# A change to a kernel

A Trainium2 kernel in raw Bass. Each change is traced through the code before it is run; then its result is given, and at the end why.

## The inputs

From the reference program:

~~~python
kernel_name = 'mk_adj_resnorm_d2_adj_r2_afcbfd'
_drawn_inputs = setup_inputs
def setup_inputs(seed: int=0):
    np.random.seed(seed)
    _w = jnp.asarray
    def _rec_inputs():
        import jax
        import jax.numpy as jnp
        _gk = jax.random.key(seed)
        x = -0.0002928 + 1 * jax.random.normal(jax.random.fold_in(_gk, 1), (8, 1024, 128), jnp.float32)
        _a = jax.random.bernoulli(jax.random.fold_in(_gk, 2), 0.0078125, (8, 1024, 1024))
        _a = jnp.logical_or(_a, jnp.swapaxes(_a, -1, -2))
        _a = jnp.logical_or(_a, jnp.eye(1024, dtype=bool))
        adj = _a.astype(jnp.int32)
        return (x, adj)
    x, adj = _rec_inputs()
    def _L0_gnn_setup():
        import jax, jax.numpy as jnp
        import numpy as np
        UNITS = 128
        NUM_HEADS = 8
        HEAD_DIM = UNITS // NUM_HEADS
        B, N = (8, 1024)
        key = jax.random.key(seed)
        ks = jax.random.split(key, 7)
        node_features = jax.random.normal(ks[0], (B, N, UNITS), dtype=jnp.float32)
        adjacency_matrix = jax.random.randint(ks[1], (B, N, N), 0, 2, dtype=jnp.int32)
        s = 1.0 / np.sqrt(UNITS)
        Wq = jax.random.normal(ks[2], (UNITS, UNITS), dtype=jnp.float32) * s
        Wk = jax.random.normal(ks[3], (UNITS, UNITS), dtype=jnp.float32) * s
        Wv = jax.random.normal(ks[4], (UNITS, UNITS), dtype=jnp.float32) * s
        Wo = jax.random.normal(ks[5], (UNITS, UNITS), dtype=jnp.float32) * s
        bo = jnp.zeros((UNITS,), dtype=jnp.float32)
        return {'node_features': node_features, 'adjacency_matrix': adjacency_matrix, 'Wq': Wq, 'Wk': Wk, 'Wv': Wv, 'Wo': Wo, 'bo': bo}
    _L0_gnn_all = _L0_gnn_setup()
    _L0_gnn_in = {k: v for k, v in _L0_gnn_all.items() if k in ('Wq', 'Wk', 'Wv', 'Wo', 'bo')}
    del _L0_gnn_all
    def _L1_gnn_setup():
        import jax, jax.numpy as jnp
        import numpy as np
        B, S, DIN, DOUT = (8, 1024, 128, 128)
        ALPHA = 0.2
        NEG = -9000000000000000.0
        key = jax.random.key(seed)
        k1, k2, k3, k4 = jax.random.split(key, 4)
        x = jax.random.normal(k1, (B, S, DIN), dtype=jnp.float32)
        adj = jax.random.randint(k2, (B, S, S), 0, 2, dtype=jnp.int32)
        limW = float(np.sqrt(6.0 / (DIN + DOUT)))
        lima = float(np.sqrt(6.0 / (2 * DOUT + 1)))
        W = jax.random.uniform(k3, (DOUT, DIN), jnp.float32, -limW, limW)
        a = jax.random.uniform(k4, (1, 2 * DOUT), jnp.float32, -lima, lima)
        return {'x': x, 'adj': adj, 'W': W, 'a': a}
    _L1_gnn_all = _L1_gnn_setup()
    _L1_gnn_in = {k: v for k, v in _L1_gnn_all.items() if k in ('W', 'a')}
    del _L1_gnn_all
    return {'x': x, 'adj': adj, 'L0_gnn_Wq': _L0_gnn_in['Wq'], 'L0_gnn_Wk': _L0_gnn_in['Wk'], 'L0_gnn_Wv': _L0_gnn_in['Wv'], 'L0_gnn_Wo': _L0_gnn_in['Wo'], 'L0_gnn_bo': _L0_gnn_in['bo'], 'L1_gnn_W': _L1_gnn_in['W'], 'L1_gnn_a': _L1_gnn_in['a']}
def setup_inputs(seed=0):
    import zlib
    import numpy as np
    out = dict(_drawn_inputs(seed))
    spreads = {'L0_gnn_bo': (0.0, 0.1)}
    factors = {}
    for name, (base, spread) in spreads.items():
        noise = np.random.default_rng([zlib.crc32(name.encode()), seed]).standard_normal(out[name].shape)
        drawn = base * np.exp(spread * noise) if base else spread * noise
        out[name] = jnp.asarray(drawn.astype(out[name].dtype))
    for name, factor in factors.items():
        out[name] = (out[name] * factor).astype(out[name].dtype)
    return out
~~~

## The kernel

This version passes the check below. Parts that the changes do not touch are left out, as marked.

~~~python
from contextlib import ExitStack
import concourse.bass as bass
from concourse import mybir
ALU = mybir.AluOpType
ACT = mybir.ActivationFunctionType
F32 = mybir.dt.float32
BF16 = mybir.dt.bfloat16
I32 = mybir.dt.int32
AX_X = mybir.AxisListType.X
EPS = 1e-5
ALPHA = 0.2
BIG = 2.0 ** 30
FLOOR = -1.0e8
NEG_STEP = 4
KPART = (0, 0, 1, 1, 0, 2)
QPART = (0, 1, 0, 1, 2, 0)
BLOCKS = len(KPART)
UNITS = 64
MASKED_BY = ("ssss" "sssm" "ssss" "ssss"
             "ssmm" "msms" "ssmm" "mssm"
             "sssm" "smsm" "sssm" "ssmm"
             "mssm" "ssdm" "mssm" "sssm")
SP_AT = {
# ... lines 24 to 29 left out
PE_AT = {
    0: [("out0", -2)], 3: [("out7", -2)], 6: [("out4", -2)], 7: [("ctx1", -1)], 9: [("out6", -2)], 10: [("out3", -2)],
    11: [("ctx0", -1)], 14: [("out1", -2), ("ctxT", -1)], 15: [("out2", -2)], 17: [("wo", -1), ("out5", -2)],
    19: [("q", 1)], 22: [("k", 1)], 27: [("x1T", -1)], 30: [("cc", 1)], 32: [("h0", -1)], 35: [("fi", -1)],
    39: [("h1", -1)], 62: [("v0", 1)], 63: [("v1", 1)],
}
ACT_AT = {
    2: [("mask1", 0)], 4: [("acc1", -1)], 8: [("mask2", 0)], 12: [("mask3", 0)], 14: [("ctxT", -1)],
    15: [("mask4", 0)], 17: [("mask5", 0)], 19: [("q", 1), ("mask6", 0)], 22: [("k", 1)], 24: [("mask7", 0)],
    26: [("x1T", -1)], 30: [("cc", 1)], 32: [("h0", -1)], 35: [("fi", -1)], 36: [("acc0", 0)], 39: [("h1", -1)],
    40: [("exp0", -1)], 45: [("exp1", -1)], 48: [("exp2", -1)], 52: [("exp3", -1)], 54: [("exp4", -1)],
    60: [("exp5", -1)], 62: [("v0", 1), ("exp6", -1), ("exp7", -1)], 63: [("v1", 1), ("mask0", 1)],
}
POOL_AT = {
    6: [("pow1", -1)], 17: [("pow3", -2)], 22: [("pow2", -2), ("hsum", -1)], 51: [("residual", 0)],
}
DVE_AT = {
    1: [("out7", -2)], 5: [("out4", -2)], 7: [("ctx1", -1)], 9: [("out6", -2), ("out3", -2)], 10: [("ctx0", -1)],
    12: [("out1", -2)], 14: [("out2", -2)], 16: [("wo", -1), ("out5", -2), ("stats1", -1)], 17: [("aggr1", -1)],
    18: [("stats3", -2), ("q0", 1)], 20: [("q1", 1)], 21: [("k0", 1), ("norm1", -1)], 25: [("aggr3", -2)],
    26: [("stats2", -2)], 27: [("cc", 1)], 31: [("k1", 1)], 32: [("xsum", 1)], 34: [("aggr2", -2), ("h0", -1)],
    35: [("atts0", -1)], 38: [("atts1", -1)], 42: [("atts2", -1)], 45: [("atts3", -1)],
    46: [("atts4", -1), ("h1", -1)], 54: [("atts5", -1)], 56: [("atts6", -1), ("norm2", -2)], 58: [("atts7", -1)],
    59: [("norm3", -2)], 62: [("out0", -1)],
}
CONTEXT_AFTER = 8
TILED = ("...." "t..." "t..." ".t.."
# ... lines 57 to 59 left out
K_RUNS = ((0, 3), (3, 2), (5, 1))
Q_COPIES = ((0, 1, 2), (3, 4), (5,))
OFFSET_BITS = -70
EXPONENT = 40.0
FARTHEST = 60.0
def jobs_at(table, b, pos, batches):
    return [(name, b + off) for name, off in table.get(pos, []) if 0 <= b + off < batches]
def context_at(b, pos, batches):
    me, n = (b, pos - CONTEXT_AFTER) if pos >= CONTEXT_AFTER else (b - 1, pos + UNITS - CONTEXT_AFTER)
    return (me, n // 4) if n % 4 == 0 and 0 <= me < batches else None
def ring_plan(batches):
    uses = []
    for b in range(-1, batches + 2):
        for pos in range(UNITS):
            if 0 <= b < batches:
                uses.append(("unit", b, pos))
            uses += [(name, me, 0) for name, me in jobs_at(PE_AT, b, pos, batches)
                     if not (me == batches - 1 and name[:3] == "out")]
    slot = {use: i % 3 for i, use in enumerate(uses)}
    holder = {use: uses[i - 3] if i >= 3 else None for i, use in enumerate(uses)}
    return slot, holder, uses[-3:]
def masked_count(b, u):
    return b * (UNITS - MASKED_BY.count("m")) + u + 1 - MASKED_BY[:u + 1].count("m")
def build_fast(nc, sems, needed, x, xT, adjT, Wq, Wk, Wv, Wo, bo, W, a, out):
    B, N, D = x.shape
    H = 8
    HD = D // H
    T = N // 128
    HALF = N // 2
    HG = 4
    NG = H // HG
    QUADS = NG * T
    QW = N // 4
    SCALE = 1.0 / float(HD) ** 0.5
    KROWS = BLOCKS * HD
    SROWS = KROWS + 1
    HW = D + 3
    VW = 32
    NORM_WEIGHT = 0.5078125
    TINY = 2.0 ** OFFSET_BITS
    X1_NORM = 1.001 * float(D) ** 0.5
    HIGHEST = X1_NORM * ((1.0 - ALPHA) ** 2 + 1.0) ** 0.5
    WIDEST = X1_NORM * ((1.0 - ALPHA) ** 2 + (1.0 + ALPHA) ** 2) ** 0.5
    STACK_DMAS = 5
    SUMS = 2 * VW + 1
    RAW = 2
    slot, holder, last_uses = ring_plan(B)
    with ExitStack() as ctx:
        def sb(name, shape, dt):
            return ctx.enter_context(nc.sbuf_tensor(name, shape, dt))
        def sem(name):
            return sems.enter_context(nc.semaphore(name))
        slots = [ctx.enter_context(nc.psum_tensor(f"slot{i}", [128, N], F32)) for i in range(3)]
        acc = ctx.enter_context(nc.psum_tensor("acc", [128, N], F32))
        ident = sb("ident", [128, 128], F32)
        ones = sb("ones", [128, 128], F32)
        same = sb("same", [128, 128], BF16)
        headsum = sb("headsum", [128, VW], BF16)
        wq = sb("wq", [D, D], F32)
# ... lines 119 to 137 left out
        raw = [sb(f"raw{i}", [128, N], I32) for i in range(RAW)]
        masks = [sb(f"mask{i}", [128, T, N], BF16) for i in range(2)]
        qst = sb("qst", [SROWS, H, N], BF16)
        kst = sb("kst", [SROWS, H, N], BF16)
        vst = [sb(f"vst{i}", [128, T, H, HD + 1], F32) for i in range(2)]
        weights = sb("weights", [128, 3 * HG, N], F32)
# ... lines 144 to 163 left out
        hsum = sb("hsum", [SUMS, D], F32)
        hrest = ones[0:SUMS]
        hparts = sb("hparts", [SUMS, D + 1], BF16)
        pick = sb("pick", [SUMS, 128], BF16)
# ... lines 168 to 183 left out
        q_scratch = nc.dram_tensor("q_scratch", [H, BLOCKS, HD, N], BF16, kind="Internal").ap()
        k_scratch = nc.dram_tensor("k_scratch", [H, 3, HD, N], BF16, kind="Internal").ap()
        flag_scratch = nc.dram_tensor("flag_scratch", [1, 128], I32, kind="Internal").ap()
        shift_scratch = nc.dram_tensor("shift_scratch", [H, N], BF16, kind="Internal").ap()
        PSUM_JOBS = ["q", "k", "cc", "v0", "v1", "ctx0", "ctx1", "ctxT", "wo", "x1T", "h0", "h1", "fi",
# ... lines 189 to 232 left out
        dve_step = sem("dve_step")
        pool_step = sem("pool_step")
        def slot_of(name, me, u=0):
            return slots[slot[name, me, u]]
        def free_for(name, me, u=0):
            was = holder[name, me, u]
            if was is None:
                return exp_done, 0
            return released(*was)
        def released(job, b, n):
            if job != "unit":
                return taken[job], b + 1
            if MASKED_BY[n] == "d":
                return masked, masked_count(b, n)
            return exp_done, b * UNITS + n + 1
        def attention_of(me, k):
            if me == B - 1:
                return [*slots, acc][k // 2][:, k % 2 * HALF:k % 2 * HALF + D + 1]
            return slot_of(f"out{k}", me)[:, 0:D + 1]
        def buffer(b, n):
            return (b * QUADS + n) % 3
# ... lines 254 to 256 left out
        def _(sp):
            def load_xT(b):
                if b > 0:
                    for name in ("q", "k", "v0", "v1"):
                        sp.wait_ge(full[name], b)
                    sp.wait_ge(xsum_made, b)
                sp.dma_start(xT_sb[:], xT[b]).then_inc(xT_in, 16)
            def load_x(b):
                if b > 0:
                    sp.wait_ge(taken["wo"], b)
                sp.dma_start(x_sb[:], x[b].rearrange("(t p) d -> p t d", p=128)).then_inc(x_in, 16)
            def load_raw(b, t):
                if b * T + t >= RAW:
                    sp.wait_ge(masks_made, b * T + t - RAW + 1)
                sp.dma_start(raw[t % RAW][:], adjT[b, t * 128:(t + 1) * 128, :]).then_inc(raw_in[t % RAW], 16)
            def send_parts(b, s):
                if b > 0:
                    for g in range(NG):
                        sp.wait_ge(stack_in[g], b * 16 * STACK_DMAS)
                sp.wait_ge(parts_made, 2 * b + s + 1)
                for i in range(3):
                    for to in [q_scratch[:, r] for r in Q_COPIES[i]] if s == 0 else [k_scratch[:, i]]:
                        sp.dma_start(to, parts[s][i]).then_inc(parts_out[s], 16)
            def send_shift(b):
                if b > 0:
                    for g in range(NG):
                        sp.wait_ge(stack_in[g], b * 16 * STACK_DMAS)
                sp.wait_ge(taken["cc"], b + 1)
                sp.dma_start(shift_scratch, negshift[:]).then_inc(shift_out, 16)
            def load_stack(b, g, what):
                if b > 0:
                    sp.wait_ge(full["unit"], (b - 1) * UNITS + (g + 1) * UNITS // NG)
                heads = slice(g * HG, (g + 1) * HG)
                if what == "q":
                    sp.wait_ge(parts_out[0], (b + 1) * 96)
                    sp.dma_start(qst[0:KROWS, heads], q_scratch[heads].rearrange("h i d n -> (i d) h n")).then_inc(stack_in[g], 16)
                elif what == "k":
                    sp.wait_ge(parts_out[1], (b + 1) * 48)
                    for r, n in K_RUNS:
                        sp.dma_start(kst[r * HD:(r + n) * HD, heads],
                                     k_scratch[heads, 0:n].rearrange("h i d n -> (i d) h n")).then_inc(stack_in[g], 16)
                else:
                    sp.wait_ge(shift_out, (b + 1) * 16)
                    sp.dma_start(qst[KROWS:SROWS, heads], shift_scratch[heads].rearrange("(o h) n -> o h n", o=1)).then_inc(stack_in[g], 16)
            def store(b, k):
                sp.wait_ge(y_made[k], b + 1)
                tt = slice(4 * k, 4 * k + 4)
                sp.dma_start(out[b].rearrange("(t p) d -> p t d", p=128)[:, tt], x1[b % 2][:, tt]).then_inc(out_done[b % 2], 16)
            def job(name, me):
# ... lines 306 to 319 left out
            def send_flags():
                sp.wait_ge(too_far_made, 1)
                sp.dma_start(flag_scratch.rearrange("o h -> h o"), too_far[:]).then_inc(flags_out, 16)
                sp.wait_ge(flags_out, 16)
                sp.dma_start(too_far_row[:], flag_scratch).then_inc(flags_in, 16)
# ... lines 325 to 328 left out
                with nc.allow_non_contiguous_dma(reason="a is 256 numbers"):
                    sp.dma_start(dst[:], src).then_inc(consts_in, 16)
            for t in range(RAW):
                load_raw(0, t)
            sp.dma_start(bo_all[:], bo_row.to_broadcast([128, D])).then_inc(bo_in, 16)
            for b in range(-1, B + 2):
                for pos in range(UNITS):
                    for name, me in jobs_at(SP_AT, b, pos, B):
                        if not (b == -1 and name in ("xT", "raw0", "raw1")):
                            job(name, me)
                    if b == B - 1 and pos == UNITS - 1:
                        send_flags()
            for i in range(2):
                sp.wait_ge(out_done[i], 32 * len(range(i, B, 2)))
        @block.tensor
        def _(pe):
            kw = dict(start=True, stop=True)
            def unit(b, u):
                n, i = divmod(u, HG)
                g, t = divmod(n, T)
                h = g * HG + i
                ps = slot_of("unit", b, u)
                if b == 0 and u == 0:
                    pe.wait_ge(consts_made, 2)
                if u % (UNITS // NG) == 0:
                    pe.wait_ge(stack_in[g], (b + 1) * 16 * STACK_DMAS)
                pe.wait_ge(*free_for("unit", b, u))
                by_pe = MASKED_BY[u] == "m"
                if by_pe:
                    pe.wait_ge(masks_made, b * T + t + 1)
                if TILED[u] == "t":
                    for c in range(2):
                        cols = slice(c * HALF, (c + 1) * HALF)
                        for i in range(4):
                            rows = slice(VW * i, VW * (i + 1))
                            keys = slice(t * 128 + VW * i, t * 128 + VW * (i + 1))
                            mm = pe.matmul(ps[rows, cols], kst[:, h, keys], qst[:, h, cols], start=True, stop=not by_pe)
                    for c in range(2 if by_pe else 0):
                        cols = slice(c * HALF, (c + 1) * HALF)
                        for i in range(4):
                            rows = slice(VW * i, VW * (i + 1))
                            mm = pe.matmul(ps[rows, cols], same[:, rows], masks[b % 2][:, t, cols], start=False, stop=True)
                else:
                    for c in range(2):
                        cols = slice(c * HALF, (c + 1) * HALF)
                        mm = pe.matmul(ps[:, cols], kst[:, h, t * 128:(t + 1) * 128], qst[:, h, cols], start=True, stop=not by_pe)
                    for c in range(2 if by_pe else 0):
                        cols = slice(c * HALF, (c + 1) * HALF)
                        mm = pe.matmul(ps[:, cols], same[:], masks[b % 2][:, t, cols], start=False, stop=True)
                mm.then_inc(full["unit"], 1)
            def context(b, n):
                g, t = divmod(n, T)
                by = MASKED_BY[HG * n:HG * n + HG]
                if "m" in by:
                    pe.wait_ge(exp_done, b * UNITS + HG * n + by.rindex("m") + 1)
                if by != "mmmm":
                    pe.wait_ge(masked, masked_count(b, HG * n + HG - 1))
                if t == 0:
                    pe.wait_ge(acc_read, b * NG + g)
                    pe.wait_ge(taken["v0"], b + 1)
                    pe.wait_ge(taken["v1"], b + 1)
                    if b == 0 and g == 0:
                        pe.wait_ge(unorm_made, 1)
                for c in range(2):
                    cols = slice(c * HALF, (c + 1) * HALF)
                    for i in range(HG):
                        mm = pe.matmul(acc[VW * i:VW * i + HD + 1, cols], vst[b % 2][:, t, g * HG + i],
                                       weights[:, HG * buffer(b, n) + i, cols], start=(t == 0), stop=(t == T - 1))
                mm.then_inc(contexts_done, 1)
            def att_of(j, k):
                return atts[:, k // 2, j, k % 2 * 128:k % 2 * 128 + 128]
            begun = []
            def last_outs(me):
                pe.wait_ge(acc_read, B * NG)
                for use in last_uses:
                    pe.wait_ge(*released(*use))
                for j in range(T):
                    pe.wait_ge(atts_made, me * T + j + 1)
                    for k in range(T):
                        pe.matmul(attention_of(me, k), att_of(j, k), hst[:, j, 0:D + 1], start=(j == 0), stop=False)
                pe.wait_ge(hsum_split, me + 1)
                for k in range(T):
                    pe.matmul(attention_of(me, k), pick[:], hparts[:], start=False, stop=True).then_inc(full[f"out{k}"], 1)
            def job(name, me):
                if name[:3] == "out":
                    if me == B - 1:
                        if not begun:
                            begun.append(name)
                            last_outs(me)
                        return
                    k = int(name[3])
                    pe.wait_ge(*free_for(name, me))
                    pe.wait_ge(atts_made, (me + 1) * T)
                    pe.wait_ge(hsum_split, me + 1)
                    to = attention_of(me, k)
                    for j in range(T):
                        pe.matmul(to, att_of(j, k), hst[:, j, 0:D + 1], start=(j == 0), stop=False)
                    pe.matmul(to, pick[:], hparts[:], start=False, stop=True).then_inc(full[name], 1)
                    return
                ps = slot_of(name, me)
                pe.wait_ge(*free_for(name, me))
                if name in ("q", "k"):
                    pe.wait_ge(xT_in, (me + 1) * 16)
                    if me == 0:
                        pe.wait_ge(wqk_in, 32)
                    for c in range(2):
                        cols = slice(c * HALF, (c + 1) * HALF)
                        mm = pe.matmul(ps[:, cols], (wq if name == "q" else wk)[:], xT_sb[:, cols], **kw)
                elif name == "cc":
                    pe.wait_ge(squares_made, 2 * me + 2)
                    for s in range(2):
                        for c in range(2):
                            cols = slice(c * HALF, (c + 1) * HALF)
                            mm = pe.matmul(ps[VW * s:VW * (s + 1), cols], headsum[:], squares[s][:, cols], **kw)
                elif name in ("v0", "v1"):
                    pe.wait_ge(xT_in, (me + 1) * 16)
                    if me == 0:
                        pe.wait_ge(consts_in, 64)
                    for t in range(4):
                        u = 4 * int(name[1]) + t
                        mm = pe.matmul(ps[:, t * 128:(t + 1) * 128], xT_sb[:, u * 128:(u + 1) * 128], wv[:], **kw)
                    if name == "v1":
                        pe.wait_ge(xsum_made, me + 1)
                        if me == 0:
                            pe.wait_ge(consts_made, 2)
                        for g in range(NG):
                            mm = pe.matmul(ps[:, HALF + g:HALF + g + 1], wvpad[:, g].rearrange("p h w -> p (h w)"),
                                           xsum[:], **kw)
                elif name in ("ctx0", "ctx1"):
                    pe.wait_ge(acc_read, me * NG + NG)
                    for t in range(4):
                        for g in range(NG):
                            u = 4 * int(name[3]) + t
                            mm = pe.transpose(ps[:, (t * NG + g) * 128:(t * NG + g + 1) * 128],
                                              ctxT[g][:, u * 128:(u + 1) * 128], ident[:])
                elif name == "ctxT":
                    for t in range(T):
                        if t % 4 == 0:
                            pe.wait_ge(taken[f"ctx{t // 4}"], me + 1)
                        mm = pe.transpose(ps[:, t * 128:(t + 1) * 128], ctxn[:, t], ident[:])
                elif name == "wo":
                    pe.wait_ge(taken["ctxT"], me + 1)
                    for t in range(T):
                        mm = pe.matmul(ps[:, t * 128:(t + 1) * 128], ctxnT[:, t * 128:(t + 1) * 128], wo[:], **kw)
                elif name == "x1T":
                    pe.wait_ge(x1_made, me + 1)
                    for t in range(T):
                        mm = pe.transpose(ps[:, t * 128:(t + 1) * 128], x1[me % 2][:, t], ident[:])
                elif name in ("h0", "h1"):
                    pe.wait_ge(taken["x1T"], me + 1)
                    for t in range(4):
                        u = 4 * int(name[1]) + t
                        at = t // 2 * HALF + t % 2 * (D + 2)
                        mm = pe.matmul(ps[:, at:at + D + 2], x1T[:, u * 128:(u + 1) * 128], wh[:], **kw)
                    if name == "h1":
                        at = HALF + 2 * (D + 2)
                        mm = pe.matmul(ps[0:SUMS, at:at + D], x1sum[:].to_broadcast([D, SUMS]), wh[:, 0:D], **kw)
                elif name == "fi":
                    pe.wait_ge(taken["x1T"], me + 1)
                    for c in range(2):
                        cols = slice(c * HALF, (c + 1) * HALF)
                        mm = pe.matmul(ps[:, cols], uwide[:], x1T[:, cols], **kw)
                mm.then_inc(full[name], 1)
            def fold_second_layer():
                pe.wait_ge(consts_in, 64)
                pe.wait_ge(consts_made, 2)
                for c in range(2):
                    pe.matmul(acc[:, c * HALF:(c + 1) * HALF], ident[:], turn2[:, c * HALF:(c + 1) * HALF], **kw)
                pe.transpose(acc[:, 0:D], w_of, ident[:])
                pe.matmul(acc[:, D:D + 2], w_of, acol[:], **kw)
                pe.matmul(acc[:, 256:256 + D], w_of, awide, **kw)
                mm = pe.matmul(acc[:, 386:387], dencol.rearrange("p h w -> p (h w)"), ones[:, 0:1], **kw)
                mm.then_inc(setup_mm, 1)
            for b in range(-1, B + 2):
                for pos in range(UNITS):
                    if 0 <= b < B:
                        unit(b, pos)
                    if at := context_at(b, pos, B):
                        context(*at)
                    for name, me in jobs_at(PE_AT, b, pos, B):
                        job(name, me)
                        if me == 0 and name == "k":
                            fold_second_layer()
                    if b == -1 and pos == UNITS - 1:
                        pe.wait_ge(usq_made, 1)
                        pe.matmul(acc[:, 384:386], ones[:], usq[:], **kw).then_inc(unorm_mm, 1)
        @block.scalar
        def _(act):
            def exp_unit(b, u):
                n, i = divmod(u, HG)
                ps = slot_of("unit", b, u)
                act.wait_ge(full["unit"], b * UNITS + u + 1)
                if MASKED_BY[u] == "d":
                    to = ps[:]
                else:
                    if b * QUADS + n >= 3:
                        act.wait_ge(contexts_done, b * QUADS + n - 2)
                    to = weights[:, HG * buffer(b, n) + i]
                act.activation(to, ps[:], ACT.Exp, scale=SCALE).then_inc(exp_done, 1)
            def make_mask(b, t):
                if b > 1:
                    act.wait_ge(atts_summed, (b - 1) * T)
                m = t % RAW
                act.wait_ge(raw_in[m], (b * (T // RAW) + t // RAW + 1) * 16)
                act.activation(masks[b % 2][:, t], raw[m][:], ACT.Relu, bias=cutoff[:], scale=-BIG).then_inc(masks_made, 1)
            def read_acc(b, g):
                act.wait_ge(contexts_done, b * QUADS + (g + 1) * T)
                act.wait_ge(taken["v1"], b + 1)
                if g == 0:
                    act.wait_ge(full["ctx0"], b)
                    act.wait_ge(full["ctx1"], b)
                else:
                    act.wait_ge(atts_summed, b * T)
                act.activation(ctxT[g], acc[:], ACT.Identity, bias=vbias[b % 2][:, g:g + 1]).then_inc(acc_read, 1)
            def exp_atts(b, j):
                if j % 4 == 0:
                    act.wait_ge(expbias_made, 2 * b + j // 4 + 1)
                act.wait_ge(atts_summed, b * T + j + 1)
                act.activation(atts[:, :, j, :], atts[:, :, j, :], ACT.Exp, bias=expbias[:, j:j + 1]).then_inc(atts_made, 1)
            def job(name, me):
                if name[:3] == "acc":
                    read_acc(me, int(name[3]))
                    return
# ... lines 552 to 569 left out
                elif name in ("v0", "v1"):
                    tt = slice(4 * int(name[1]), 4 * int(name[1]) + 4)
                    if me > 1:
                        act.wait_ge(contexts_done, (me - 1) * QUADS)
                    ins = act.activation(vst[me % 2][:, tt, :, 0:HD],
                                         ps[:, 0:HALF].rearrange("p (t h d) -> p t h d", t=4, h=H), ACT.Copy)
                    if name == "v1":
                        if me > 1:
                            act.wait_ge(acc_read, (me - 1) * NG)
                        act.wait_ge(unorm_made, 1)
                        ins = act.activation(vbias[me % 2][:], ps[:, HALF:HALF + NG], ACT.Identity, bias=denbias[:], scale=TINY)
                elif name == "ctxT":
                    act.wait_ge(full["ctx0"], me + 1)
                    act.wait_ge(full["ctx1"], me + 1)
                    ins = act.activation(ctxnT[:], ps[:], ACT.Copy)
                elif name == "x1T":
                    ins = act.activation(x1T, ps[:], ACT.Copy, accum_out=x1sum[:])
                elif name in ("h0", "h1"):
                    k = int(name[1])
                    act.wait_ge(atts_summed, me * T)
# ... lines 590 to 595 left out
                    if name == "h1":
                        at = HALF + 2 * (D + 2)
                        act.wait_ge(hsum_split, me)
                        ins = act.activation(hsum[:], ps[0:SUMS, at:at + D], ACT.Copy, scale=TINY)
# ... lines 600 to 603 left out
            def copy_folded():
                act.wait_ge(setup_mm, 1)
                act.activation(wh[:, 0:D], acc[:, 0:D], ACT.Copy)
                act.activation(wh[:, D:D + 1], acc[:, D + 1:D + 2], ACT.Copy, scale=ALPHA - 1.0)
                act.activation(wh[:, D + 1:D + 2], acc[:, D + 1:D + 2], ACT.Copy)
                act.activation(ucol[:], acc[:, D:D + 2], ACT.Copy)
                act.activation(uwide[:], acc[:, 256:256 + D], ACT.Copy, scale=1.0 - ALPHA).then_inc(setup_copied, 1)
            for b in range(-1, B + 2):
                for pos in range(UNITS):
                    if 0 <= b < B:
                        exp_unit(b, pos)
                    for name, me in jobs_at(ACT_AT, b, pos, B):
                        job(name, me)
                        if me == 0 and name == "cc":
                            copy_folded()
        @block.gpsimd
        def _(pool):
            chain = {"n": 6}
            def link(ins):
                chain["n"] += 1
                ins.then_inc(pool_step, 1)
                pool.wait_ge(pool_step, chain["n"])
            pool.memset(ones[:], 1.0)
            pool.memset(same[:], -1.0)
            pool.memset(headsum[:], NORM_WEIGHT).then_inc(pool_step, 1)
            pool.wait_ge(pool_step, 1)
            pool.affine_select(out=ident[:], in_=ones[:], compare_op=ALU.is_equal, fill=0.0, base=0,
                               pattern=[[-1, 128]], channel_multiplier=1).then_inc(pool_step, 1)
            pool.wait_ge(pool_step, 2)
            pool.affine_select(out=headsum[:], in_=headsum[:], compare_op=ALU.is_ge, fill=0.0, base=0,
                               pattern=[[-HD, VW]], channel_multiplier=1).then_inc(pool_step, 1)
            pool.wait_ge(pool_step, 3)
            pool.affine_select(out=headsum[:], in_=headsum[:], compare_op=ALU.is_ge, fill=0.0, base=HD - 1,
                               pattern=[[HD, VW]], channel_multiplier=-1).then_inc(pool_step, 1)
            pool.wait_ge(pool_step, 4)
            pool.affine_select(out=same[:], in_=same[:], compare_op=ALU.is_equal, fill=0.0, base=0,
                               pattern=[[-1, 128]], channel_multiplier=1)
            pool.memset(half[:], 0.5)
            pool.memset(cutoff[:], BIG / 2.0)
            pool.memset(exponent[:], -0.5).then_inc(pool_step, 1)
            pool.wait_ge(pool_step, 5)
            pool.memset(pick[:], 0.0).then_inc(pool_step, 1)
            pool.wait_ge(pool_step, 6)
            for i in range(3):
                link(pool.memset(pick[VW * i:VW * i + 1], 1.0))
            pool.memset(kst[KROWS:SROWS], 1.0).then_inc(consts_made, 1)
            def inverse_root(b, k):
                i, tt = (0, slice(0, T)) if k == 0 else (1, slice(4 * k - 4, 4 * k))
                pool.wait_ge(vareps_made[k], b + 1)
                pool.tensor_tensor(rstd[i][:, tt], vareps[i][:, tt], exponent[:, tt], ALU.pow).then_inc(rstd_made[k], 1)
            def split_sum(b):
                pool.wait_ge(taken["h1"], b + 1)
                for t in range(T):
                    pool.wait_ge(full[f"out{t}"], b)
                second, third = slice(VW, 2 * VW), slice(2 * VW, SUMS)
                link(pool.tensor_copy(hparts[:, 1:D + 1], hsum[:]))
                link(pool.tensor_tensor(hrest, hsum[:], hparts[:, 1:D + 1], ALU.subtract))
                link(pool.tensor_copy(hparts[second, 1:D + 1], hrest[second]))
                link(pool.tensor_copy(hparts[third, 1:D + 1], hrest[third]))
                pool.tensor_tensor(hparts[third, 1:D + 1], hrest[third], hparts[third, 1:D + 1],
                                   ALU.subtract).then_inc(hsum_split, 1)
                pool.wait_ge(hsum_split, b + 1)
            def residual(b):
                pool.wait_ge(x_in, (b + 1) * 16)
                pool.tensor_tensor(x_sb[:], x_sb[:], bo_all[:].unsqueeze(1).to_broadcast([128, T, D]),
                                   ALU.add).then_inc(xb_made, 1)
            def job(name, me):
                if name == "hsum":
                    split_sum(me)
                elif name[:3] == "pow":
                    inverse_root(me, int(name[3]) - 1)
                else:
                    residual(me)
            pool.wait_ge(bo_in, 16)
            pool.wait_ge(unorm_made, 1)
            pool.wait_ge(pool_step, 5)
            pool.tensor_tensor(uroot[:], unorm[:], half[:], ALU.pow).then_inc(uroot_made, 1)
            for b in range(-1, B + 2):
# ... lines 682 to 685 left out
        def _(dve):
            chain = {"n": 0}
            def link(ins):
                chain["n"] += 1
                ins.then_inc(dve_step, 1)
                dve.wait_ge(dve_step, chain["n"])
            def mask_unit(b, u):
                n, i = divmod(u, HG)
                to = weights[:, HG * buffer(b, n) + i]
                dve.wait_ge(masks_made, b * T + n % T + 1)
                dve.wait_ge(exp_done, b * UNITS + u + 1)
                if MASKED_BY[u] == "s":
                    at = to
                else:
                    if b * QUADS + n >= 3:
                        dve.wait_ge(contexts_done, b * QUADS + n - 2)
                    at = slot_of("unit", b, u)[:]
                dve.scalar_tensor_tensor(out=to, in0=masks[b % 2][:, n % T], scalar=0.0, in1=at, op0=ALU.is_equal,
                                         op1=ALU.mult).then_inc(masked, 1)
            def sum_atts(b, j):
                if j == 0:
                    dve.wait_ge(parts_out[0], min(b + 3, B) * 96)
                    dve.wait_ge(parts_out[1], min(b + 3, B) * 48)
                    dve.wait_ge(full["cc"], min(b + 3, B))
                    for t in range(T):
                        dve.wait_ge(full[f"out{t}"], b)
# ... lines 712 to 714 left out
                dve.scalar_tensor_tensor(out=atts[:, :, j, :], in0=fi_all[:].rearrange("p (q n) -> p q n", q=4),
                                         scalar=hst[:, j, D + 1:D + 2],
                                         in1=masks[b % 2][:, j].rearrange("p (q n) -> p q n", q=4), op0=ALU.max,
                                         op1=ALU.subtract).then_inc(atts_summed, 1)
            def make_mask(b, t):
                if b > 1:
                    dve.wait_ge(atts_summed, (b - 1) * T)
                m = t % RAW
                dve.wait_ge(raw_in[m], (b * (T // RAW) + t // RAW + 1) * 16)
                dve.tensor_scalar(masks[b % 2][:, t], raw[m][:], 0, BIG, ALU.is_le, ALU.mult).then_inc(masks_made, 1)
            def split_first(b, s):
                name = "qk"[s]
                ps = slot_of(name, b)
                dve.wait_ge(full[name], b + 1)
                dve.wait_ge(part0_made, 2 * b + s + 1)
                dve.wait_ge(parts_made, 2 * b + s)
                if b > 2:
                    dve.wait_ge(full["out2"], b - 2)
                    dve.wait_ge(full["out3"], b - 2)
                dve.tensor_tensor(rest, ps[:], parts[s][0], ALU.subtract).then_inc(taken[name], 1)
                dve.tensor_tensor(squares[s], parts[s][0], parts[s][0], ALU.mult).then_inc(squares_made, 1)
            def split_second(b, s):
                dve.wait_ge(taken["qk"[s]], b + 1)
                link(dve.tensor_copy(parts[s][1], rest))
                dve.tensor_tensor(parts[s][2], rest, parts[s][1], ALU.subtract).then_inc(parts_made, 1)
            def divide_contexts(b, k):
                name = f"ctx{k}"
                dve.wait_ge(full[name], b + 1)
                view = slot_of(name, b)[:].rearrange("p (t h d) -> p t h d", t=4, h=H)
                tt = slice(4 * k, 4 * k + 4)
                dve.wait_ge(full["h0"], b)
                dve.wait_ge(full["h1"], b)
                dve.wait_ge(full["fi"], b)
                link(dve.reciprocal(rden[:, tt], view[:, :, :, HD]))
                dve.tensor_tensor(ctxn[:, tt].rearrange("p t (h d) -> p t h d", h=H), view[:, :, :, 0:HD],
                                  rden[:, tt].unsqueeze(3).to_broadcast([128, 4, H, HD]), ALU.mult).then_inc(taken[name], 1)
            def layer_norm_stats(i, tt, src):
                for t in tt:
                    ins = dve.bn_stats(stats[i][:, t], src[:, t])
                link(ins)
            def layer_norm_aggr(i, k, tt):
                dve.memset(carrier[:], 0.0)
                for t in tt:
                    ins = dve.bn_aggr(meanvar[i][:, t], stats[i][:, t])
                link(ins)
                at = slice(tt[0], tt[-1] + 1)
                dve.tensor_scalar(vareps[i][:, at], meanvar[i][:, at, 1], EPS, None, ALU.add).then_inc(vareps_made[k], 1)
            def normalise(b, i, k, tt, src, dst, done):
                dve.wait_ge(rstd_made[k], b + 1)
                for t in tt:
                    ins = dve.tensor_scalar(dst[:, t], src[:, t], meanvar[i][:, t, 0:1], rstd[i][:, t:t + 1],
                                            ALU.subtract, ALU.mult)
                ins.then_inc(done, 1)
            def add_residual(b):
                dve.wait_ge(full["wo"], b + 1)
                dve.wait_ge(xb_made, b + 1)
                dve.tensor_tensor(y[:].rearrange("p t d -> p (t d)"), slot_of("wo", b)[:],
                                  x_sb[:].rearrange("p t d -> p (t d)"), ALU.add).then_inc(taken["wo"], 1)
                dve.wait_ge(taken["wo"], b + 1)
            def add_attention(b, k):
                name = f"out{k}"
                dve.wait_ge(full[name], b + 1)
                ps = attention_of(b, k)
                link(dve.reciprocal(rout[:, k:k + 1], ps[:, 0:1]))
                dve.scalar_tensor_tensor(out=x1[b % 2][:, k], in0=ps[:, 1:D + 1], scalar=rout[:, k:k + 1],
                                         in1=x1[b % 2][:, k], op0=ALU.mult, op1=ALU.add).then_inc(taken[name], 1)
            def job(name, me):
# ... lines 782 to 791 left out
                elif name == "cc":
# ... lines 793 to 797 left out
                    dve.scalar_tensor_tensor(out=worst[:, me:me + 1], in0=widest[0:H], scalar=-1.0, in1=negkmax[:],
                                             op0=ALU.mult, op1=ALU.add).then_inc(worst_made, 1)
                elif name in ("h0", "h1"):
                    k = int(name[1])
                    dve.wait_ge(taken[name], me + 1)
# ... lines 803 to 832 left out
            def find_too_far():
                dve.wait_ge(worst_made, B)
                link(dve.tensor_reduce(worst[:, B:B + 1], worst[:, 0:B], AX_X, ALU.min))
                link(dve.tensor_scalar(worst[:, B:B + 1], worst[:, B:B + 1], 2.0 * (FARTHEST - EXPONENT / SCALE / 2.0), None, ALU.add))
                link(dve.tensor_tensor(margin[0:H], margin[0:H], worst[:, B:B + 1], ALU.min))
                dve.tensor_scalar(too_far[:], margin[:], 0.0, None, ALU.is_lt).then_inc(too_far_made, 1)
            dve.memset(dencol, 0.0)
# ... lines 840 to 847 left out
            def spread_weights():
                dve.wait_ge(consts_in, 64)
                dve.tensor_copy(wvpad[:, :, :, 0:HD], wv[:].rearrange("p (g h d) -> p g h d", g=NG, h=HG))
                dve.tensor_copy(awide, acol[:, 0:1].to_broadcast([D, D])).then_inc(consts_made, 1)
            def square_folded():
                dve.wait_ge(setup_copied, 1)
                dve.tensor_tensor(usq[:], ucol[:], ucol[:], ALU.mult).then_inc(usq_made, 1)
            def read_folded():
                dve.wait_ge(unorm_mm, 1)
                dve.tensor_reduce(unorm[:], acc[:, 384:386], AX_X, ALU.add)
                dve.tensor_copy(denbias[:], acc[:, 386:387]).then_inc(unorm_made, 1)
            def bound_logits():
                dve.wait_ge(uroot_made, 1)
                dve.tensor_scalar(bound[:], uroot[:], -HIGHEST, EXPONENT, ALU.mult, ALU.add)
                dve.tensor_scalar(margin[:], uroot[:], -WIDEST, FARTHEST, ALU.mult, ALU.add).then_inc(bound_made, 1)
                dve.wait_ge(bound_made, 1)
            for b in range(-1, B + 2):
                for pos in range(UNITS):
                    if 0 <= b < B and MASKED_BY[pos] != "m":
                        mask_unit(b, pos)
                    for name, me in jobs_at(DVE_AT, b, pos, B):
                        job(name, me)
                        if me == 0 and name == "q1":
                            spread_weights()
                    if b == -1 and pos == UNITS - 1:
                        square_folded()
                        read_folded()
                    if b == 0 and pos == 20:
                        bound_logits()
                    if b == B - 1 and pos == 8:
                        find_too_far()
            dve.wait_ge(flags_in, 16)
            dve.tensor_reduce(needed[:], too_far_row[:], AX_X, ALU.max).then_inc(dve_step, 1)
def build_exact(nc, sems, needed, x, xT, adj, adjT, Wq, Wk, Wv, Wo, bo, W, a, out):
    B, N, D = x.shape
    H = 8
    HD = D // H
    T = N // 128
    HALF = N // 2
    CH = T // 2
    HG = 4
    NG = H // HG
    SCALE = 1.0 / float(HD) ** 0.5
    KROWS = BLOCKS * HD
    SROWS = KROWS + 3
    HW = D + 3
    VW = 32
    with ExitStack() as ctx:
        def sb(name, shape, dt):
            return ctx.enter_context(nc.sbuf_tensor(f"exact_{name}", shape, dt))
        def sem(name):
            return sems.enter_context(nc.semaphore(f"exact_{name}"))
        slots = [ctx.enter_context(nc.psum_tensor(f"exact_slot{i}", [128, N], F32)) for i in range(3)]
        acc = ctx.enter_context(nc.psum_tensor("exact_acc", [128, N], F32))
        ident = sb("ident", [128, 128], F32)
        identb = sb("identb", [128, 128], BF16)
        ones = sb("ones", [128, 128], F32)
        negones = sb("negones", [128, 128], F32)
        wq = sb("wq", [D, D], F32)
# ... lines 907 to 924 left out
        parts = [[sb(f"{n}part{i}", [128, N], BF16) for i in range(3)] for n in "qk"]
        qst = sb("qst", [SROWS, H, N], BF16)
        kst = sb("kst", [SROWS, H, N], BF16)
        vst = sb("vst", [128, T, H, VW], F32)
        vsum = sb("vsum", [128, H, VW], F32)
# ... lines 930 to 956 left out
        scratch = nc.dram_tensor("exact_parts_scratch", [2, 3, H, HD, N], BF16, kind="Internal").ap()
        negscratch = nc.dram_tensor("exact_neg_scratch", [3, H * T, 128], BF16, kind="Internal").ap()
# ... lines 959 to 961 left out
        jobs += [("unit", g, t, i) for g in range(NG) for t in range(T) for i in range(HG)]
        jobs += ["ctx0", "ctx1", "ctxT", "wo", "x1T", "h0", "h1", "hsum", "runT", "row1", "row2",
                 "out0", "out1"]
        slot_of = {j: n % 3 for n, j in enumerate(jobs)}
# ... lines 966 to 969 left out
        def free_for(b, job):
            return slot_free[slot_of[job]], b * uses[slot_of[job]] + use_of[job]
        def full(b, job):
            return slot_full[slot_of[job]], b * uses[slot_of[job]] + use_of[job] + 1
        def read_by(b, job):
            return slot_free[slot_of[job]], b * uses[slot_of[job]] + use_of[job] + 1
        def alone(eng, at):
            eng.memset(carrier[:, at:at + 1], 0.0)
# ... lines 978 to 1008 left out
        dve_step = sem("dve_step")
        pool_step = sem("pool_step")
        DVE_STEPS = 46
        SETUP_STEPS = 1
# ... lines 1013 to 1015 left out
        def _(sp):
            run = sp.value_load(needed[:], min_val=0, max_val=1)
            with sp.If(run > 0):
# ... lines 1019 to 1023 left out
                def batch(b):
# ... lines 1025 to 1043 left out
                    for r in range(BLOCKS):
                        rows = slice(r * HD, (r + 1) * HD)
                        sp.dma_start(qst[rows], scratch[0, QPART[r]].rearrange("h d n -> d h n")).then_inc(stacks_in, 16)
                        sp.dma_start(kst[rows], scratch[1, KPART[r]].rearrange("h d n -> d h n")).then_inc(stacks_in, 16)
                    sp.wait_ge(negparts_made, b + 1)
                    for i in range(3):
                        sp.dma_start(negscratch[i], negparts[i][:]).then_inc(negparts_out, 16)
                    sp.wait_ge(negparts_out, b * 48 + 48)
                    sp.dma_start(qst[KROWS:SROWS],
                                 negscratch.rearrange("i (h t) n -> i h (t n)", h=H)).then_inc(negmax_made, 16)
                    sp.wait_ge(y_out, b + 1)
# ... lines 1055 to 1060 left out
        def _(pe):
            run = pe.value_load(needed[:], min_val=0, max_val=1)
            with pe.If(run > 0):
                kw = dict(start=True, stop=True)
                pe.wait_ge(consts_in, 96)
                pe.wait_ge(consts_made, 2)
                pe.transpose(slots[0][:, 0:D], w_of[:], ident[:])
                pe.matmul(slots[0][:, D:D + 2], w_of[:], acol[:], **kw)
                pe.matmul(slots[0][:, 256:256 + D], w_of[:], a1wide[:], **kw).then_inc(setup_mm, 1)
                pe.wait_ge(setup_copied, 1)
                def batch(b):
                    pe.wait_ge(x_in, b * 32 + 32)
                    for job, w in (("q", wq), ("k", wk)):
                        pe.wait_ge(*free_for(b, job))
                        ps = slots[slot_of[job]]
                        for c in range(2):
                            cols = slice(c * HALF, (c + 1) * HALF)
                            mm = pe.matmul(ps[:, cols], w[:], xT_sb[:, cols], **kw)
                        mm.then_inc(slot_full[slot_of[job]], 1)
                    pe.wait_ge(*free_for(b, "v"))
                    ps = slots[slot_of["v"]]
                    for t in range(T):
                        mm = pe.matmul(ps[:, t * 128:(t + 1) * 128], xT_sb[:, t * 128:(t + 1) * 128], wv[:], **kw)
                    mm.then_inc(slot_full[slot_of["v"]], 1)
                    pe.wait_ge(*free_for(b, "vsum"))
                    ps = slots[slot_of["vsum"]]
                    pe.wait_ge(*read_by(b, "v"))
                    for t in range(T):
                        mm = pe.matmul(ps[:, 0:H * VW], ones[:], vst[:, t].rearrange("p h d -> p (h d)"),
                                       start=(t == 0), stop=(t == T - 1))
                    mm.then_inc(slot_full[slot_of["vsum"]], 1)
                    pe.wait_ge(stacks_in, b * 32 * BLOCKS + 32 * BLOCKS)
                    for h in range(H):
                        for t in range(T):
                            pe.wait_ge(*free_for(b, ("max", h, t)))
                            ps = slots[slot_of[("max", h, t)]]
                            for c in range(2):
                                cols = slice(c * HALF, (c + 1) * HALF)
                                mm = pe.matmul(ps[:, cols], qst[0:KROWS, h, t * 128:(t + 1) * 128],
                                               kst[0:KROWS, h, cols], **kw)
                            mm.then_inc(slot_full[slot_of[("max", h, t)]], 1)
                    pe.wait_ge(*free_for(b, "negmax"))
                    ps = slots[slot_of["negmax"]]
                    pe.wait_ge(dve_step, SETUP_STEPS + b * DVE_STEPS + NEG_STEP)
                    mm = pe.matmul(ps[0:H * T, 0:128], negmax[:], ident[:], **kw)
                    mm.then_inc(slot_full[slot_of["negmax"]], 1)
                    pe.wait_ge(negmax_made, b * 16 + 16)
                    pe.wait_ge(masks_made, (b + 1) * 2 * CH)
                    def scores(g, t, i):
                        h = g * HG + i
                        job = ("unit", g, t, i)
                        pe.wait_ge(*free_for(b, job))
                        ps = slots[slot_of[job]]
                        for c in range(2):
                            cols = slice(c * HALF, (c + 1) * HALF)
                            pe.matmul(ps[:, cols], identb[:], biasT[:, t, cols], start=True, stop=False)
                            mm = pe.matmul(ps[:, cols], kst[:, h, t * 128:(t + 1) * 128], qst[:, h, cols],
                                           start=False, stop=True)
                        mm.then_inc(slot_full[slot_of[job]], 1)
# ... lines 1120 to 1279 left out
        def _(pool):
            run = pool.value_load(needed[:], min_val=0, max_val=1)
            with pool.If(run > 0):
                pool.memset(ones[:], 1.0)
                pool.memset(negones[:], -1.0)
                pool.memset(exponent[:], -0.5).then_inc(pool_step, 1)
                pool.wait_ge(pool_step, 1)
                pool.affine_select(out=ident[:], in_=ones[:], compare_op=ALU.is_equal, fill=0.0, base=0,
                                   pattern=[[-1, 128]], channel_multiplier=1).then_inc(pool_step, 1)
                pool.wait_ge(pool_step, 2)
                pool.tensor_copy(identb[:], ident[:]).then_inc(consts_made, 1)
                pool.wait_ge(bo_in, 16)
# ... lines 1292 to 1308 left out
        def _(dve):
            run = dve.value_load(needed[:], min_val=0, max_val=1)
            with dve.If(run > 0):
                steps = [0]
                base = [0]
                def link(ins):
                    steps[0] += 1
                    ins.then_inc(dve_step, 1)
                    dve.wait_ge(dve_step, base[0] + steps[0])
# ... lines 1318 to 1338 left out
                def batch(b):
# ... lines 1340 to 1387 left out
                    for g in range(NG):
                        dve.wait_ge(units_used, b * H * T + (g + 1) * HG * T)
                        dve.tensor_copy(ctxT[:, g], acc[:]).then_inc(acc_read, 1)
                    for k in range(2):
                        dve.wait_ge(*full(b, f"ctx{k}"))
# ... lines 1393 to 1474 left out
def kernel(x, adj, L0_gnn_Wq, L0_gnn_Wk, L0_gnn_Wv, L0_gnn_Wo, L0_gnn_bo, L1_gnn_W, L1_gnn_a):
# ... lines 1476 to 1488 left out
    for name, v in ins.items():
        arrays[f"in_{name}"] = v
        args.append(nc.dram_tensor(f"in_{name}", v.shape, mybir.dt.from_np(v.dtype), kind="ExternalInput").ap())
    args.append(nc.dram_tensor("out_0", x.shape, F32, kind="ExternalOutput").ap())
    x_, xT, adj_, adjT, *rest = args
    with ExitStack() as outer:
        needed = outer.enter_context(nc.sbuf_tensor("needed", [1, 1], I32))
# ... lines 1496 to 1500 left out
~~~

## The check

Each version is built for the chip and then run in the instruction-level simulator with its race detector on. The run must end, and the outputs must be finite and agree with the reference within bounds. A version can fail by a data race, a semaphore race, a deadlock, NaN or inf, wrong values, a read of memory that it has not written, or a refusal by the build. The simulator fills memory that was never written with NaN and refuses most reads of bytes that still belong to an earlier tile. The race detector takes semaphore waits and drains, with what follows from them, as order. Queue order serves between TensorE's matmuls and transposes, except in the row-tile case below; on another engine it does not order a compute instruction's write after an earlier compute instruction's read, whatever the distance. It also counts as data races, when nothing orders them, two engines on one PSUM bank and 32-partition quadrant, reads included; two matmuls from different row tiles of one tiling mode into one bank and quadrant; and two Pool instructions in which different Q7 cores both read or both write the same 16 partitions, the cores being counted from each operand's start partition. A wait on an engine's compute instruction covers its earlier compute instructions. Most reads of SBUF or PSUM bytes last written under another tensor's name are refused, padding included.

## Change 1, to the kernel above

~~~diff
--- before.py
+++ after.py
@@ -371,7 +371,9 @@
                 else:
                     for c in range(2):
                         cols = slice(c * HALF, (c + 1) * HALF)
-                        mm = pe.matmul(ps[:, cols], kst[:, h, t * 128:(t + 1) * 128], qst[:, h, cols], start=True, stop=not by_pe)
+                        for r in range(4):
+                            rr = slice(32 * r, min(97, 32 * r + 32))
+                            mm = pe.matmul(ps[:, cols], kst[rr, h, t * 128:(t + 1) * 128], qst[rr, h, cols], start=r == 0, stop=r == 3 and not by_pe)
                     for c in range(2 if by_pe else 0):
                         cols = slice(c * HALF, (c + 1) * HALF)
                         mm = pe.matmul(ps[:, cols], same[:], masks[b % 2][:, t, cols], start=False, stop=True)
~~~

### Trace

1. The diff has one hunk, in `unit` on the tensor queue, in the `else` branch (units with `TILED[u] != "t"`).
   - It replaces one score matmul per column half by four, with `rr = slice(32 * r, min(97, 32 * r + 32))`, all into `ps[:, cols]`.
   - Operands are `kst[rr, h, ...]` and `qst[rr, h, cols]`. Flags become `start=r == 0` and `stop=r == 3 and not by_pe`.
   - No buffer, semaphore or wait is added. `mm` is still the last matmul issued.

2. Rows covered. `BLOCKS = len(KPART)` = 6 and `HD` = 16, so `KROWS` = 96 and `SROWS` = 97. The slices are 0:32, 32:64, 64:96 and 96:min(97,128) = 96:97. Together they are rows 0..96, each once. The contraction is complete, and row 96 is the shift row against the row of ones. The sum is mathematically unchanged.

3. Are the operands legal? Stationary is bf16 [32, 128] (last one [1, 128]), moving is bf16 [32, 512] (last one [1, 512]), output is fp32 [128, 512] in PSUM. The start partitions 0, 32, 64, 96 are the permitted row positions, and both operands of each matmul share one. The output is 512 fp32 = 2 KiB, one bank. Nothing here gives the build a reason to refuse.

4. Are the bytes written before being read? The wait `pe.wait_ge(stack_in[g], (b + 1) * 16 * STACK_DMAS)` stands at u = 0 and 32, with `STACK_DMAS` = 5: one q load, three k loads, one shift load. `kst[KROWS:SROWS]` comes from the memset that increments `consts_made`, and `pe.wait_ge(consts_made, 2)` at b=0, u=0 covers it. The rows read are those read before, so this closes.

5. Accumulation flags. For c=0, r=0 has start=True, r=1..3 have start=False. For c=1 the same holds in the other bank. For an "m" unit stop is False on all four, and the mask matmul that follows uses start=False, stop=True. For "s" and "d" units r=3 stops. In queue order this would give the right sum.

6. First trip by hand. The printed start of `TILED` is "....", so u = 0 at b = 0 takes the `else` branch. `MASKED_BY[0]` is "s". For c=0 the tensor queue receives:
   - r=0: partitions 0..31, writes slot bank A, partitions 0..127;
   - r=1: partitions 32..63, writes the same bank A, partitions 0..127;
   - r=2: partitions 64..95, same bank A;
   - r=3: partition 96, same bank A.
   For c=1 the same four go to bank B, the slot's second bank.

7. Are these four in different row tiles? The row tile follows from where the SBUF operands start. A matmul of K=32 starting at partition 32 can only sit in a 32-row tile at row 32, and the K=1 one at partition 96 sits in the tile at row 96. The output width M is 128 for all, so the mode is the same: 32 rows by 128 columns. At least r=1 and r=3 are certainly different tiles of one mode, and r=0 and r=2 take rows 0 and 64 by their K=32.

8. Does queue order close the overlap? The check grants queue order between TensorE instructions except across row tiles. The Trainium skill's page "PSUM — Partial Sum Buffer" states that two TensorE writes from different row tiles of one tiling mode into one bank and quadrant raise the collision error, or give silently wrong sums when small, and that software must synchronise them. Here each quadrant of bank A is written by all four. Between them the loop has no `wait_ge` and no `then_inc`; the only increment is `mm.then_inc(full["unit"], 1)` after both halves. Nothing orders r=0 before r=1.

9. Would the "t" branch already have this pattern? There `rows = slice(VW * i, VW * (i + 1))` cuts output partitions, while the contraction stays all 97 rows. Those are column tiles in separate quadrants, with one row tile. The changed branch is different: shared quadrants, separate row tiles.

10. Remaining places. A middle trip, u = 18 (`MASKED_BY[18]` is "m"), if it takes this branch, adds mask matmuls with K=128 after the four; the same four then collide before them. At b = 7, u = 63 ("s") the pattern depends on the `TILED` tail, which is left out; the verdict does not need it. The consumer in `exp_unit` waits `full["unit"]` at b*64+u+1, still one increment per unit, so no count shifts and no deadlock arises.

11. Weighing. Coverage, flags, operand legality and semaphore counts all hold, and in issue order the values would be right. The fault is the unordered accumulation by different row tiles into one bank and quadrant, present on every schedule from the first unit of batch 0. The forecast is a data race reported as a PSUM conflict between tensor matmuls.

Verdict before the run: it fails with a data race (chance of passing: 4 in 100).

### Result

The version failed with a data race.

~~~text
PsumBankConflict: PSUM bank conflict (core 0): PE WRITE(slot2) and the earlier PE WRITE(slot2) both use PSUM bank 4, partitions 0-31, and nothing orders them: the earlier instruction is PE instruction #26 and engine PE is only synchronized with PE instructions through #14. PSUM collision: two Tensor Engine matmuls from different row tiles (stationary operands at SBUF partitions 0 and 32, tiling mode 32x128) write the same PSUM bank quadrant (partitions 0-127 and 0-127) without ordering. The PE array runs different row tiles of one tiling mode concurrently; on trn2 this is NRT error 1004 (PSUM_COLLISION) at 4 or more fp32 columns per matmul and silently wrong sums at 1-2 columns.
Prior Instruction I-646 :  PE Matmult wait:S[cc_taken]>=1 out=[dt.float32@slot2_set:[[1024, 128], [1, 512]]] in=[dt.bfloat16@qst_set:[[8192, 32], [1, 512]], dt.bfloat16@kst_set:[[8192, 32], [1, 128]]] start_tensor_calc=True stop_tensor_calc=False tile_size=(32, 128) tile_position=(0, 0) 
Current Instruction I-647 :  PE Matmult out=[dt.float32@slot2_set:[[1024, 128], [1, 512]]] in=[dt.bfloat16@qst_set+262144:[[8192, 32], [1, 512]], dt.bfloat16@kst_set+262144:[[8192, 32], [1, 128]]] start_tensor_calc=False stop_tensor_calc=False tile_size=(32, 128) tile_position=(32, 0) 
~~~

## Trying a fix

Step 8 found it. I-646 at tile_position (0, 0) is r=0 and I-647 at (32, 0) is r=1, mode 32x128, both in bank 4 of slot2. PE is synchronized only through #14, not #26. Completion waits between row tiles are needed.

~~~diff
--- before.py
+++ after.py
@@ -233,4 +233,5 @@
         dve_step = sem("dve_step")
         pool_step = sem("pool_step")
+        tile_step = sem("tile_step")
         def slot_of(name, me, u=0):
             return slots[slot[name, me, u]]
@@ -344,4 +345,5 @@
         def _(pe):
             kw = dict(start=True, stop=True)
+            tiles_done = {"n": 0}
             def unit(b, u):
                 n, i = divmod(u, HG)
@@ -370,9 +372,13 @@
                             mm = pe.matmul(ps[rows, cols], same[:, rows], masks[b % 2][:, t, cols], start=False, stop=True)
                 else:
-                    for c in range(2):
-                        cols = slice(c * HALF, (c + 1) * HALF)
-                        for r in range(4):
-                            rr = slice(32 * r, min(97, 32 * r + 32))
+                    for r in range(4):
+                        rr = slice(32 * r, min(97, 32 * r + 32))
+                        for c in range(2):
+                            cols = slice(c * HALF, (c + 1) * HALF)
                             mm = pe.matmul(ps[:, cols], kst[rr, h, t * 128:(t + 1) * 128], qst[rr, h, cols], start=r == 0, stop=r == 3 and not by_pe)
+                        if r < 3 or by_pe:
+                            tiles_done["n"] += 1
+                            mm.then_inc(tile_step, 1)
+                            pe.wait_ge(tile_step, tiles_done["n"])
                     for c in range(2 if by_pe else 0):
                         cols = slice(c * HALF, (c + 1) * HALF)
~~~

Each row tile now writes both banks, and the next starts only after a wait on its last matmul, so no two row tiles overlap; in "m" units the mask matmuls wait too. The last score matmul of other units still carries only full["unit"]. Each wait counts all increments issued so far, at most 64 * 4 * 8 = 2048. One added semaphore and the changed fp32 summing order are small risks, so a pass is likely. Chance of passing: 88 in 100.

The patched version passed the check.

The pass confirms that completion waits between row tiles cure the fault; it was not run on a chip. The contraction stays split in four, but the overlap of a unit's row tiles is given up. "so no two row tiles overlap" is too wide: outside "m" units the patch adds no wait on r=3, so it may overlap the next unit's r=0 where that one is in another slot, harmlessly. Whether "m" units need the wait before their mask matmuls was not tested alone.

## Why change 1 failed

The rule stands in the check's text and on the Trainium skill's PSUM page: queue order does not serve across row tiles of one mode on one bank and quadrant. Before the change, one matmul over all 97 rows kept the contraction in one instruction and one row tile, so queue order was enough. A chip would be harmed: at 512 columns the skill page and the message give error 1004. No chip run is shown.

The trace in hindsight. The forecast was right. Steps 7 and 8 decided it, and they hold.

Step 10 is false in `u = 63 ("s")`: the last group of `MASKED_BY` is "sssm", so entry 63 is "m". In the same step, u = 18 is indeed "m", but its taking the changed branch rests on a guess, since the printed part of `TILED` ends at entry 15. Neither bears on the finding.

The result settles the tile mode inferred in step 7 for r=0 and r=1, printed as `tile_size=(32, 128)`, and places the failure at the first unit, as step 6 had it.

To carry over. When a change splits a matmul's contraction by SBUF start partition, check whether the pieces become different row tiles of one tiling mode writing the same PSUM bank and quadrant. Correct start flags and queue order do not order them.
